# A change to a kernel

A Trainium2 kernel in raw Bass. Each change is traced through the code before it is run; then its result is given, and at the end why.

## The inputs

The reference program's inputs, by name, type and shape:

~~~text
x: float32 [128, 32, 256]
ctx_1024: float32 [128, 257, 256]
L0_xattn_Wq: float32 [256, 256]
L0_xattn_bq: float32 [256]
L0_xattn_Wk: float32 [256, 256]
L0_xattn_bk: float32 [256]
L0_xattn_Wv: float32 [256, 256]
L0_xattn_bv: float32 [256]
L0_xattn_Wo: float32 [256, 256]
L0_xattn_bo: float32 [256]
L0_attn_q_w: float32 [256, 256]
L0_attn_q_b: float32 [256]
L0_attn_k_w: float32 [256, 256]
L0_attn_k_b: float32 [256]
L0_attn_v_w: float32 [256, 256]
L0_attn_v_b: float32 [256]
L0_attn_o_w: float32 [256, 256]
L0_attn_o_b: float32 [256]
L0_attn_qn_scale: float32 [256]
L0_attn_kn_scale: float32 [256]
L0_ffn_gate_w: float32 [256, 8]
L0_ffn_gate_b: float32 [8]
L0_ffn_w1: float32 [8, 256, 1024]
L0_ffn_b1: float32 [8, 1024]
L0_ffn_w2: float32 [8, 1024, 256]
L0_ffn_b2: float32 [8, 256]
~~~

## The kernel

This version passes the check below. Parts that the changes do not touch are left out, as marked.

~~~python
from contextlib import ExitStack
import numpy as np
import concourse.bass as bass
from concourse import mybir
F32 = mybir.dt.float32
F32R = mybir.dt.float32r
BF16 = mybir.dt.bfloat16
I32 = mybir.dt.int32
ALU = mybir.AluOpType
ACT = mybir.ActivationFunctionType
AX = mybir.AxisListType
P = 128
B, L, D = 128, 32, 256
S = 257
SM = 256
H, HD = 16, 16
C = D // P
TB = P // L
T = B * L // P
HH = H // C
MT = H * L // P
# ... lines 22 to 27 stand in the diff
_at = 0
for _name, _n in (("ident", P), ("tri", P), ("ones", P), ("spread", 2 * P), ("diag", L), ("cos", HD), ("sin", HD),
                  ("even", 1), ("odd", 1), ("rank", E), ("token", 1), ("mhalf", 1), ("sentinel", 1)):
    CONST[_name] = (_at, _at + _n)
    _at += _n
NCONST = _at
def constants():
# ... lines 35 to 38 left out
    put("ident", np.eye(P))
    put("tri", p[:, None] <= p[None, :])
    put("ones", 1.0)
    put("spread", np.concatenate([(4 * m + p[:, None] // L) == p[None, :] // HD for m in range(2)], 1))
    put("diag", p[:, None] % L == np.arange(L)[None, :])
    inv_freq = 1.0 / np.float32(10000.0) ** (np.arange(0, HD, 2, dtype=np.float32) / HD)
    angle = (p % L).astype(np.float32)[:, None] * inv_freq[None, :].astype(np.float32)
# ... lines 46 to 51 left out
    put("token", (E * CAP + p)[:, None])
# ... lines 53 to 63 left out
def floor0(count):
    return max(count, 0)
def build(nc, a, out):
    ctx = ExitStack()
    with ctx:
        def sb(name, shape, dt=F32):
            return ctx.enter_context(nc.sbuf_tensor(name, shape, dt))
# ... lines 71 to 74 left out
        slots = nc.dram_tensor("slots", (E * CAP, ROW), F32, kind="Internal").ap()
# ... lines 76 to 90 left out
        lastT, nlast = sb("lastT", [P, C, B]), sb("nlast", [P, C, B])
# ... lines 92 to 96 left out
        qz = sb("qz", [P, 2, C, TB, 2, L])
        nmx, esum, rsum = sb("nmx", [P, MT]), sb("esum", [P, MT]), sb("rsum", [P, MT])
        prob = sb("prob", [P, MT, S])
        probT = sb("probT", [P, C, 2, HH * L])
# ... lines 101 to 110 left out
        row = sb("row", [P, ROW])
# ... lines 112 to 120 left out
        cumoh, pos = sb("cumoh", [P, E]), sb("pos", [P, 1])
        first, slot, off, kept, slotf = (sb(n, [P, 1]) for n in ("first", "slot", "off", "kept", "slotf"))
        sloti, sloti_a, sloti_z = (sb(n, [P, 1], I32) for n in ("sloti", "sloti_a", "sloti_z"))
        w1 = sb("w1", [P, 2, C, F])
        w2 = sb("w2", [P, 2, FT, D])
        ffb_rows = sb("ffb_rows", [E * (FT + C), P])
# ... lines 127 to 140 stand in the diff
        gather = ps("gather", [P, C, 2, P])
        sh_c = shared[:, 0:C * P].rearrange("p (c n) -> p c n", c=C)
        spare = score[:, 1, 0:C * P]
        spare2_c = score[:, 3, 0:C * P].rearrange("p (c n) -> p c n", c=C)
        spare_c = spare.rearrange("p (c n) -> p c n", c=C)
        counts = score[:, 3, C * P:C * P + E]
        sh_heads, k_heads, s_heads = (x[:, 0:H * (HD + 1)].rearrange("p (h d) -> p h d", d=HD + 1)
                                      for x in (shared, kps, score[:, 2, :]))
        A, Z = T - 2, T - 1
        half_c = score[:, 2, 0:C * P].rearrange("p (c n) -> p c n", c=C)
        last_c = vps[:, 0, :].rearrange("p (c n) -> p c n", c=C)
        halves2 = shared[:, 0:D], score[:, 2, 0:D]
        chunks = vps[:, 0, 0:P], spare[:, 0:P]
        row_z, x1b_z = ctxT[:, 0, 0].rearrange("p j s -> p (j s)"), ctxT[:, 0, 1, 0, 0:D]
        names = """const_in wq_in wkv_in weights_in bf_consts scaled zeroed last_in nlast_done bk_done vlast_done last_ps
            xq_in bq_in xr_in xn_stat xn_pow xn_done qt_ps xnT_done q_ps qT_done bq_done
            k_done k_evac v_done v_evac s_done max_done exp_done rsum_done norm_done
            pt_done pta_evac ptb_evac pv_done ext_step
            xrb_done o1_ps x1_step x1_done x1_pow y1_done sq_done rms_step rrms_done x1b_done y1t_ps
            qk_ps qk_done qkc_done qks_done rope_done v2_ps v2_done qkt_ps qkT_done qbd2_in s2_ps sig_flat
            pv2_ps ssum_step att2n_done at2_ps att2_done o2_ps x2_step x2_done x2_pow y2_done x2_out
            y2t_ps y2T_done g_ps route_step logit_done ex_done oh_done cum_ps pos_step cum_read seen_done pos_done
# ... lines 163 to 168 stand in the diff
        ctx_in = [sem("ctx_in0"), sem("ctx_in1")]
        block = ctx.enter_context(nc.Block())
        def settle(eng):
            eng.sem_inc(s["settled"], 1)
        def load_paired(eng, dst, src, done):
            for n in range(C):
                for e in range(C):
                    eng.dma_start(dst[:, n, e * P:(e + 1) * P].rearrange("p (m x) -> p m x", m=4),
                                  paired(src[n * P:(n + 1) * P, :])[:, e]).then_inc(s[done], 16)
# ... lines 178 to 190 left out
        def once(t, n=0):
            return t == n
# ... lines 193 to 195 left out
        def _(sp):
            def load_ctx(t, r):
                sp.wait_ge(s["ctx_parts"], floor0(TB * (t - 1) + 2 * r + 2))
                b = TB * t + 2 * r
                for c in range(C):
                    sp.dma_start(ctxT[:, r, c], a["ctxT"][c * P:(c + 1) * P, bass.ds(b, 2), :]).then_inc(ctx_in[r], 16)
            def load_x(dst, t, done):
                sp.dma_start(dst[:, :], a["x"][bass.ds(P * t, P), :]).then_inc(s[done], 16)
            def send_diag(src, dst, done):
                for h in range(HH):
                    sp.dma_start(dst(h), src(h)).then_inc(s[done], 16)
            load_x(xq, 0, "xq_in")
            load_ctx(0, 0)
            sp.dma_start(const[:, :], a["const"]).then_inc(s["const_in"], 16)
            load_paired(sp, wq, a["Wq"], "wq_in")
            load_ctx(0, 1)
            for m in range(4):
                sp.dma_start(b_q[32 * m:32 * m + 32, :], a["bq"][64 * m:64 * m + 64].rearrange("(e x) -> x e", e=C),
                             allow_slow_non_contiguous=True).then_inc(s["bq_in"], 16)
            load_ctx(1, 0)
            def load_weights():
                for dst, src in ((qn, "qn"), (kn, "kn")):
                    sp.dma_start(dst[:, :], a[src].rearrange("(c p) -> p c", c=C),
                                 allow_slow_non_contiguous=True).then_inc(s["weights_in"], 16)
                for dst, src in ((aqk[:, :, 0:D], "q_w"), (aqk[:, :, D:2 * D], "k_w"), (av[:], "v_w"), (wo[:], "Wo"),
                                 (ao[:], "o_w"), (gw[:], "gate_w")):
                    sp.dma_start(dst, a[src].rearrange("(c p) n -> p c n", c=C)).then_inc(s["weights_in"], 16)
                for dst, src in ((r_o[:, :], "bo"), (r_v2[:, :], "v_b"), (r_o2[:, :], "o_b"),
                                 (r_qk[:, 0:D], "q_b"), (r_qk[:, D:2 * D], "k_b"), (r_g[:, :], "gate_b")):
                    sp.dma_start(dst, a[src].partition_broadcast(P)).then_inc(s["weights_in"], 16)
            def load_experts():
                for r in range(2):
                    sp.dma_start(w1[:, r], a["w1"][r, :, :].rearrange("(c p) f -> p c f", c=C)).then_inc(s[f"w1_in{r}"], 16)
                    sp.dma_start(w2[:, r], a["w2"][r, :, :].rearrange("(t p) d -> p t d", t=FT)).then_inc(s[f"w2_in{r}"], 16)
                sp.dma_start(ffb_rows[0:E * FT, :], a["b1"].rearrange("e (t p) -> (e t) p", t=FT)).then_inc(s["ffb_in"], 16)
                sp.dma_start(ffb_rows[E * FT:E * (FT + C), :], a["b2"].rearrange("e (c p) -> (e c) p", c=C)
                             ).then_inc(s["ffb_in"], 16)
            def body(i, half):
                q, xa, s1, s2 = stages(i)
                if once(i):
                    sp.wait_ge(s["xn_done"], 1)
# ... lines 237 to 240 left out
                if norms_ahead(i):
                    sp.wait_ge(s["xn_done"], i + 2)
                    load_x(xq, i + 2, "xq_in")
                if once(i, 1):
                    sp.wait_ge(s["slots_init"], 2)
                    for n in range(E * CAP // P):
                        sp.dma_start(slots[n * P:(n + 1) * P, :], row[:, :]).then_inc(s["slots_zero"], 16)
                if s1 and xa:
                    sp.wait_ge(s["x1_done"], i)
# ... lines 250 to 252 left out
                if s1:
                    if once(i, 1):
                        sp.wait_ge(s["zeroed"], 1)
                    sp.wait_ge(s["qkT_done"], i)
# ... lines 257 to 260 left out
                if once(i, 2):
                    load_experts()
                if s2:
                    store_x2(i - 2, row)
            def store_x2(t, src):
                sp.wait_ge(s["x2_done"], t + 1)
                sp.dma_start(out[bass.ds(P * t, P), :], src[:, D:2 * D]).then_inc(s["x2_out"], 16)
            tiles(body)
# ... lines 269 to 286 stand in the diff
                    sp.wait_ge(s["eo_ps"], e + 1)
# ... lines 288 to 297 stand in the diff
            mm = nc.tensor.matmul
            def last_rows():
                pe.wait_ge(s["wv_in"], 16)
                pe.wait_ge(s["last_in"], 16)
                for c in range(C):
                    for n in range(C):
                        last = mm(gather[:, c, 0], wv[:, n, c * P:(c + 1) * P], lastT[:, n, :], start=n == 0, stop=n == C - 1)
                last.then_inc(s["last_ps"], 1)
            def transpose_queries(t):
                pe.wait_ge(s["xn_done"], t + 1)
                for c in range(C):
                    last = nc.tensor.transpose(sh_c[:, c], xn[:, c * P:(c + 1) * P], k["ident"])
                last.then_inc(s["qt_ps"], 1)
            def project_queries(t):
                pe.wait_ge(s["xnT_done"], t + 1)
                for c in range(C):
                    for n in range(C):
                        last = mm(sh_c[:, c], wq[:, n, c * P:(c + 1) * P], xnT[:, n, :], start=n == 0, stop=n == C - 1)
                last.then_inc(s["q_ps"], 1)
            def keys(t, r, c, lo=0, hi=6):
# ... lines 318 to 322 left out
                for n, x, y in steps[lo:hi]:
                    last = mm(kps[:, :], wk_p[:, x, n, c * P:(c + 1) * P],
# ... lines 325 to 328 left out
            def values(t, j):
                b = TB * t + j
                pe.wait_ge(s["v_evac"], b)
                for c in range(C):
                    for n in range(C):
                        for x, y in PASSES:
                            last = mm(vps[:, c, :], ctx_p[:, x, n, j, c * P:(c + 1) * P], wv_p[:, y, n, :],
                                      start=(n, x) == (0, LO), stop=(n, y) == (C - 1, LO))
                last.then_inc(s["v_done"], 1)
            def scores(t, j, half):
# ... lines 339 to 349 left out
                for e in range(C):
                    for m in range(MT):
                        rows = slice(32 * m, 32 * m + 32)
                        last = mm(score[64 * e:64 * e + 64, m, 0:S],
                                  qz[rows, half, e, j, :, :].rearrange("p h q -> p (h q)"),
                                  kT[rows, j // 2, e, j % 2, :], start=True, stop=True)
# ... lines 356 to 359 left out
            def transpose_probs(t, j, c):
                pe.wait_ge(s["norm_done"], 2 * (TB * t + j) + c + 1)
                for g in range(2):
                    for n in range(2):
                        at = n * HH * L + g * P
                        last = nc.tensor.transpose(score[:, 2 * c, at:at + P], prob[:, 2 * c + g, n * P:(n + 1) * P],
                                                   k["ident"])
                last.then_inc(s["pt_done"], 1)
            def weighted_values(t, j):
# ... lines 369 to 372 left out
                if j == 0:
                    pe.wait_ge(s["ext_step"], floor0(2 * t))
                for c in range(C):
                    pe.wait_ge(s["ptb_evac" if c else "pta_evac"], b + 1)
                    for g in range(4):
                        for n in range(2):
                            last = mm(gather[32 * g:32 * g + 32, c, :, j * L:(j + 1) * L],
                                      vv[:, b_slot(j), n, c * P + 32 * g:c * P + 32 * g + 32],
                                      probT[:, c, n, 2 * L * g:2 * L * (g + 1)].rearrange("p (h q) -> p h q", h=2),
                                      start=n == 0, stop=n == 1)
                last.then_inc(s["pv_done"], 1)
            def project_out(x, w, ready, count, done, to=shared):
                pe.wait_ge(s[ready], count)
                for c in range(C):
                    last = mm(to[:, 0:D], x[:, c, :], w[:, c, :], start=c == 0, stop=c == C - 1)
                last.then_inc(s[done], 1)
            def transpose_rows(x, ready, t, done, to):
                pe.wait_ge(s[ready], t + 1)
                for c in range(C):
                    last = nc.tensor.transpose(to[:, c], x[:, c * P:(c + 1) * P], k["ident"])
                last.then_inc(s[done], 1)
# ... lines 394 to 415 left out
                    last = nc.tensor.transpose(shared[:, c * P:(c + 1) * P], qk[:, c * P:(c + 1) * P], k["ident"])
# ... lines 417 to 424 left out
            def self_values(t, heads, to=shared, bank="shared", ends=(H - 1,)):
# ... lines 426 to 431 left out
                for h in heads:
                    for j in range(TB):
                        rows = slice(32 * j, 32 * j + 32)
# ... lines 435 to 443 left out
            def positions(t):
# ... lines 445 to 448 left out
                mm(counts, ones_bf[:, :], seen[:, :], start=False, stop=True).then_inc(s["cum_ps"], 1)
            reader = {"shared": ("const_in", 16), "kps": ("k_evac", C * B // 2)}
            def turn(sem_name, count, bank="shared"):
# ... lines 452 to 469 left out
            def body(i, half):
# ... lines 471 to 475 left out
                between = {
                    (0, 0): once(i) and (lambda: (pe.wait_ge(s["wparts_done"], C + 1), values(0, 0))),
# ... lines 478 to 519 left out
            def transpose_biases():
                pe.wait_ge(s["ffb_in"], 32)
                pe.wait_ge(s["v_evac"], B)
                n = E * (FT + C)
                nc.tensor.transpose(vps[:, 1, 0:n], ffb_rows[:, :], k["ident"][0:n, 0:n]).then_inc(s["ffb_ps"], 1)
            def transpose_half(c0, to, count):
                pe.wait_ge(s["rope_done"], count)
                for c in range(C):
                    last = nc.tensor.transpose(to[:, c], qk[:, (c0 + c) * P:(c0 + c + 1) * P], k["ident"])
                last.then_inc(s["qkt_ps"], 1)
            def transpose_chunk(x, c, ready, count, to, done):
                pe.wait_ge(s[ready], count)
                nc.tensor.transpose(to, x[:, c * P:(c + 1) * P], k["ident"]).then_inc(s[done], 1)
            def hold(n):
                for _ in range(n):
                    mm(score[:, 0, :], wk_p[:, HI, 0, 0:P], aqk_p[:, HI, 0, :], start=True, stop=True)
            def drain():
                turn("relu_done", A + 1, "kps")
                scores2(A, kps)
                transpose_biases()
                pe.wait_ge(s["pta_evac"], B)
                pe.wait_ge(s["ptb_evac"], B)
# ... lines 542 to 547 left out
                self_values(A, range(0, 6), kps, "kps")
                turn("qk_done", Z + 2)
                project_qk(Z)
                self_values(A, range(6, 11), kps, "kps")
                hold(HOLDS[1])
                transpose_half(0, half_c, Z + 1)
                self_values(A, range(11, H), kps, "kps")
                project_v2(Z, 0, 6)
                turn("qkT_done", Z + 1)
                transpose_half(C, sh_c, Z + 2)
# ... lines 558 to 561 left out
                for c in range(C):
                    for j in range(TB):
                        last = mm(halves2[c][32 * j:32 * j + 32, :], qkT[:, C + c, 32 * j:32 * j + 32],
# ... lines 565 to 568 left out
                turn("x2_step", 3 * A + 1, "kps")
                project_out(att2, ao, "att2_done", A + 1, "o2_ps", kps)
# ... lines 571 to 576 left out
                for c in range(C):
                    pe.wait_ge(s["att2_done"], Z + 1 + c)
                    last = mm(shared[:, 0:D], att2[:, c, :], ao[:, c, :], start=c == 0, stop=c == C - 1)
                last.then_inc(s["o2_ps"], 1)
                turn("logit_done", A + 1, "kps")
                gate(A, kps)
# ... lines 583 to 586 left out
                turn("logit_done", Z + 1)
                gate(Z)
                hold(HOLDS[6])
                pe.wait_ge(s["cum_read"], Z)
                positions(Z)
                hold(HOLDS[7])
# ... lines 593 to 628 stand in the diff
                    if f == 2 and before:
# ... lines 630 to 637 stand in the diff
                            pe.wait_ge(s["hid_done"], FT * e + f + 1)
                        last = mm(ops_[:, c, :], w2[:, r, f, c * P:(c + 1) * P], hid[:, f, :],
# ... lines 640 to 645 stand in the diff
                expert(i, 0)
                expert(i, 1)
            expert(E // 2 - 1, 0)
            expert(E // 2 - 1, 1, after=False)
            transpose_results(E - 1)
        @block.scalar
        def _(act):
# ... lines 653 to 658 left out
            def copy_rows(dst, src, ready, t, done):
                act.wait_ge(s[ready], t + 1)
                af(dst, src, ACT.Copy).then_inc(s[done], 1)
            def even_heads(dst, src, ready, count, done):
                act.wait_ge(s[ready], count)
                af(dst[:, :, :], src, ACT.Copy, scale=k["even"]).then_inc(s[done], 1)
            def queries(t, half):
                act.wait_ge(s["q_ps"], t + 1)
                act.wait_ge(s["s_done"], floor0(2 * TB * (t - 1)))
                for c in range(C):
                    for h, heads in ((0, "even"), (1, "odd")):
                        last = af(qz[:, half, c, :, h, :], sh_c[:, c].rearrange("p (j q) -> p j q", j=TB), ACT.Identity,
# ... lines 671 to 681 left out
            def keys(t, r, c):
                p = 2 * t + r
                act.wait_ge(s["k_done"], 2 * p + c + 1)
                act.wait_ge(s["s_done"], floor0(2 * (2 * p - 2)))
                af(kT[:, r, c, :, 0:SM], kps[:, :].rearrange("p (j s) -> p j s", j=2), ACT.Identity, bias=b_k[:, c:c + 1],
                   scale=1.0).then_inc(s["k_evac"], 1)
            def context_hi(t, j):
                b, r = TB * t + j, j // 2
                act.wait_ge(ctx_in[r], 16 * C * (t + 1))
                act.wait_ge(s["v_done"], floor0(b - TB + 1))
# ... lines 692 to 694 left out
            def values(t, j):
                b = TB * t + j
                act.wait_ge(s["v_done"], b + 1)
                act.wait_ge(s["pv_done"], floor0(b - 1))
                af(vv[:, j % 2], vps[:, :, :], ACT.Copy).then_inc(s["v_evac"], 1)
# ... lines 700 to 714 left out
            def sigmoid_tanh(t, at=shared):
# ... lines 716 to 725 left out
            def gate_exp(t):
                act.wait_ge(s["logit_done"], t + 1)
                act.wait_ge(s["route_step"], floor0(4 * t))
# ... lines 729 to 806 left out
            def copy_chunk(dst, src, ready, count, done):
                act.wait_ge(s[ready], count)
                af(dst, src, ACT.Copy).then_inc(s[done], 1)
            def drain():
# ... lines 811 to 815 left out
                af(ffb[:, :], vps[:, 1, 0:E * (FT + C)], ACT.Copy).then_inc(s["ffb_done"], 1)
# ... lines 817 to 838 left out
            hps = [score[:, m, 0:3 * CAP].rearrange("p (f n) -> p f n", f=3) for m in range(3)]
            af(gelu_table[:, :], k["ones"][:, 0:1], ACT.Gelu_apprx_tanh)
            act.wait_ge(s["ffb_done"], 1)
            def hidden(e):
                act.wait_ge(s["eo_ps"], e)
                for f in range(FT):
                    if f % 3 == 0:
                        act.wait_ge(s["h_ps"], 3 * e + f // 3 + 1)
                    af(hid[:, f, :], hps[f // 3][:, f % 3, :], ACT.Gelu_apprx_tanh,
                       bias=b1[:, bass.ds(e, 1), f:f + 1].rearrange("p a b -> p (a b)"), scale=1.0).then_inc(s["hid_done"], 1)
# ... lines 849 to 852 left out
        def _(dve):
            v = nc.vector
            def setup_scales():
                dve.wait_ge(s["weights_in"], 16 * 14)
                for c in range(C):
                    v.tensor_scalar(aqk[:, c, 0:D], aqk[:, c, 0:D], qn[:, c:c + 1], None, ALU.mult).then_inc(s["scaled"], 1)
# ... lines 859 to 866 left out
            def norm_x(t):
# ... lines 868 to 870 left out
                v.tensor_scalar(ve["q"][:, :], mv["q"][:, 1:2], 1e-5, None, ALU.add).then_inc(s["xn_stat"], 1)
# ... lines 872 to 918 left out
            def last_values():
                dve.wait_ge(s["last_ps"], 1)
                for c in range(C):
                    v.tensor_scalar(vlast[:, :, c, :], gather[:, c, 0].rearrange("p (t j) -> p t j", j=TB), b_v[:, c:c + 1], None,
                                    ALU.add).then_inc(s["vlast_done"], 1)
            def residual1(t):
# ... lines 925 to 927 left out
                v.tensor_tensor(x1[:, :], shared[:, 0:D], xr[:, :], ALU.add).then_inc(s["x1_step"], 1)
# ... lines 929 to 931 left out
            def residual1_mean(t):
# ... lines 933 to 936 left out
                v.tensor_scalar(ve["1"][:, :], mv["1"][:, 1:2], 1e-5, None, ALU.add).then_inc(s["x1_done"], 1)
# ... lines 938 to 949 left out
            def rope_products(t):
                dve.wait_ge(s["qk_done"], t + 1)
                v.tensor_tensor(qkc[:, :].rearrange("p (h d) -> p h d", d=HD), qk[:, :].rearrange("p (h d) -> p h d", d=HD),
                                k["cos"].unsqueeze(1).to_broadcast([P, 2 * H, HD]), ALU.mult).then_inc(s["qkc_done"], 1)
# ... lines 954 to 956 left out
            def rope_add(t):
                dve.wait_ge(s["qkc_done"], t + 1)
                dve.wait_ge(s["qks_done"], t + 1)
                v.tensor_tensor(qk[:, :], qkc[:, :], qks[:, :], ALU.add).then_inc(s["rope_done"], 1)
            def evac_v2(t):
                dve.wait_ge(s["v2_ps"], t + 1)
                v.tensor_tensor(v2a[:, :, 0:HD], spare.rearrange("p (h d) -> p h d", d=HD),
                                r_v2[:, :].rearrange("p (h d) -> p h d", d=HD), ALU.add).then_inc(s["v2_done"], 1)
            def sigmoid_product(t):
                dve.wait_ge(s["sneg_exp"], t + 1)
                dve.wait_ge(s["tabs_done"], t + 1)
                v.scalar_tensor_tensor(th[:, :], tabs[:, :], 1.0, sneg[:, :], ALU.add, ALU.mult).then_inc(s["sig_flat"], 1)
            def inverse2(t, at=sh_heads):
                dve.wait_ge(s["pv2_ps"], t + 1)
                v.tensor_scalar(ssum[:, :], at[:, :, HD], 2e-8, None, ALU.add).then_inc(s["ssum_step"], 1)
                dve.wait_ge(s["ssum_step"], 2 * t + 1)
                v.reciprocal(rsum2[:, :], ssum[:, :]).then_inc(s["ssum_step"], 1)
            def weigh2(t, at=sh_heads):
                dve.wait_ge(s["ssum_step"], 2 * t + 2)
                dve.wait_ge(s["at2_ps"], t)
                v.tensor_tensor(att2n[:, :].rearrange("p (h d) -> p h d", d=HD), at[:, :, 0:HD],
                                rsum2[:, :].unsqueeze(2).to_broadcast([P, H, HD]), ALU.mult).then_inc(s["att2n_done"], 1)
            def residual2(t, at=shared, row=row):
                dve.wait_ge(s["o2_ps"], t + 1)
                if once(t):
                    dve.wait_ge(s["slots_zero"], 16 * (E * CAP // P))
# ... lines 983 to 987 left out
                v.tensor_tensor(row[:, D:2 * D], at[:, 0:D], x1b[:, :] if t < Z else x1b_z, ALU.add).then_inc(s["x2_step"], 1)
# ... lines 989 to 991 left out
            def residual2_mean(t):
# ... lines 993 to 996 left out
                v.tensor_scalar(ve["2"][:, :], mv["2"][:, 1:2], 1e-5, None, ALU.add).then_inc(s["x2_done"], 1)
# ... lines 998 to 1001 left out
            def logits(t, at=shared):
                dve.wait_ge(s["g_ps"], t + 1)
                dve.wait_ge(s["ex_done"], t)
                v.tensor_tensor(logit[:, :], at[:, 0:E], r_g[:, :], ALU.add).then_inc(s["route_step"], 1)
# ... lines 1006 to 1020 left out
            def position(t):
                dve.wait_ge(s["cum_ps"], t + 1)
                dve.wait_ge(s["oh_done"], t + 1)
                v.tensor_tensor(cumoh[:, :], counts, oh[:, :], ALU.mult).then_inc(s["cum_read"], 1)
                v.tensor_tensor(seen[:, :], seen[:, :], oh[:, :], ALU.add).then_inc(s["seen_done"], 1)
                dve.wait_ge(s["cum_read"], t + 1)
                v.tensor_reduce(pos[:, :], cumoh[:, :], AX.X, ALU.add).then_inc(s["pos_done"], 1)
# ... lines 1028 to 1031 left out
            v.tensor_scalar(nlast[:, :, :], lastT[:, :, :], -1.0, None, ALU.mult).then_inc(s["nlast_done"], 1)
# ... lines 1033 to 1041 left out
            for h, heads in ((0, "even"), (1, "odd")):
                v.tensor_scalar(b_qz[:, :, h], b_q[:, :], k[heads], None, ALU.mult).then_inc(s["bq_done"], 1)
# ... lines 1044 to 1054 left out
            def setup_constants():
# ... lines 1056 to 1061 left out
                v.tensor_copy(row[:, 2 * D + 1:ROW], k["sentinel"]).then_inc(s["slots_init"], 1)
# ... lines 1063 to 1153 left out
            def rotate_half(g):
# ... lines 1155 to 1172 left out
                v.tensor_tensor(half(qk, g), half(qkc, g), half(qks, g), ALU.add).then_inc(s["rope_done"], 1)
            def query_blocks():
                dve.wait_ge(s["qkt_ps"], T)
                dve.wait_ge(s["s2_ps"], A + 1)
                for h in range(BUILD, HH):
                    r = slice(32 * (h // 2), 32 * (h // 2) + 32)
                    v.tensor_scalar(qbd2[r, :, h, :], half_c[r], k["odd" if h % 2 else "even"][r], None, ALU.mult
                                    ).then_inc(s["qbd_dve"], 1)
                dve.wait_ge(s["qkt_ps"], T + 1)
                v.tensor_copy(qkT[:, C:2 * C, :], sh_c).then_inc(s["qkT_done"], 1)
            def sigmoid_parts():
                dve.wait_ge(s["s2_ps"], T)
                dve.wait_ge(s["sig_flat"], Z)
                for c in (1, 0):
                    dve.wait_ge(s["th_done"], Z + 1 - c)
                    v.tensor_scalar(sneg[:, c * D:(c + 1) * D], halves2[c], -1.0, 0.0, ALU.mult, ALU.max
# ... lines 1189 to 1191 left out
                v.scalar_tensor_tensor(tabs[:, :], th[:, :], -1.0, th[:, :], ALU.mult, ALU.max).then_inc(s["tabs_done"], 1)
                dve.wait_ge(s["sneg_exp"], T)
                dve.wait_ge(s["tabs_done"], T)
                v.scalar_tensor_tensor(th[:, :], tabs[:, :], 1.0, sneg[:, :], ALU.add, ALU.mult).then_inc(s["sig_flat"], 1)
            def weigh_half(c):
                h = slice(HH * c, HH * (c + 1))
                at, x = 2 * Z + 2 * c, (sh_heads, s_heads)[c]
                dve.wait_ge(s["pv2_ps"], T + c)
                v.tensor_scalar(ssum[:, h], x[:, h, HD], 2e-8, None, ALU.add).then_inc(s["ssum_step"], 1)
# ... lines 1201 to 1204 left out
                v.tensor_tensor(att2n[:, c * P:(c + 1) * P].rearrange("p (h d) -> p h d", d=HD), x[:, h, 0:HD],
                                rsum2[:, h].unsqueeze(2).to_broadcast([P, HH, HD]), ALU.mult).then_inc(s["att2n_done"], 1)
            def slot_base(t, row):
# ... lines 1208 to 1210 left out
                v.tensor_scalar(row[:, 2 * D + 1:ROW].bitcast(I32), k["token"], float(P * t - E * CAP), None, ALU.add
                                ).then_inc(s["sloti_done"], 1)
                v.tensor_scalar(slotf[:, :], top[:, :], -float(CAP), float(E * CAP - 1 - P * t), ALU.mult, ALU.add
# ... lines 1214 to 1216 left out
            def slot_number(t, to):
# ... lines 1218 to 1220 left out
                v.tensor_tensor(off[:, :], first[:, :], pos[:, :], ALU.add).then_inc(s["sloti_done"], 1)
                dve.wait_ge(s["sloti_done"], n + 4)
                v.scalar_tensor_tensor(kept[:, :], pos[:, :], float(CAP), off[:, :], ALU.is_le, ALU.mult
                                       ).then_inc(s["sloti_done"], 1)
                dve.wait_ge(s["sloti_done"], n + 5)
                v.scalar_tensor_tensor(to[:, :], kept[:, :], float(P * t), k["token"], ALU.add, ALU.add
                                       ).then_inc(s["sloti_done"], 1)
            def drain():
# ... lines 1229 to 1244 left out
                residual2(A, kps)
# ... lines 1246 to 1250 left out
                residual2(Z, shared, row_z)
                residual2_stats(Z, row_z)
                residual2_mean(Z)
                logits(A, kps)
# ... lines 1255 to 1260 left out
                logits(Z)
                choose(Z)
                slot_base(Z, row_z)
                gate_weight(Z, row_z)
                position(Z)
# ... lines 1266 to 1297 stand in the diff
                for r in range(2):
                    expert(i, r)
            expert(E // 2 - 1, 0)
            expert(E // 2 - 1, 1, after=False)
        @block.gpsimd
        def _(pool):
            g = nc.gpsimd
            def power(n, ready, count, t, done):
                pool.wait_ge(s[ready], count)
                g.tensor_tensor(rstd[n][:, :], ve[n][:, :], k["mhalf"], ALU.pow).then_inc(s[done], 1)
            def residual_bias(t):
                pool.wait_ge(s["xr_in"], 16 * (t + 1))
                g.tensor_tensor(xr[:, :], xr[:, :], r_o[:, :], ALU.add).then_inc(s["xrb_done"], 1)
            def rms(t):
                pool.wait_ge(s["sq_done"], t + 1)
                settle(pool)
                g.tensor_scalar(mse[:, :], msq[:, :], 1e-8, None, ALU.add).then_inc(s["rms_step"], 1)
                pool.wait_ge(s["rms_step"], t + 1)
                g.tensor_tensor(rrms[:, :], mse[:, :], k["mhalf"], ALU.pow).then_inc(s["rrms_done"], 1)
            def residual_bias2(t):
                pool.wait_ge(s["y1_done"], t + 1)
                pool.wait_ge(s["x2_step"], floor0(3 * (t - 1) + 1))
                g.tensor_tensor(x1b[:, :], x1[:, :], r_o2[:, :], ALU.add).then_inc(s["x1b_done"], 1)
            def slot_numbers(t):
                pool.wait_ge(s["top_done"], t + 1)
                settle(pool)
                g.tensor_scalar(first[:, :], top[:, :], -float(CAP), float(E * CAP - 1 - P * t), ALU.mult, ALU.add
                                ).then_inc(s["slot_step"], 1)
                g.tensor_scalar(slotf[:, :], k["token"], float(P * t - E * CAP), None, ALU.add).then_inc(s["slot_step"], 1)
                pool.wait_ge(s["slot_step"], 7 * t + 2)
                g.tensor_copy(row[:, 2 * D + 1:ROW].bitcast(I32), slotf[:, :]).then_inc(s["slot_step"], 1)
# ... lines 1329 to 1331 left out
                g.tensor_tensor(off[:, :], slot[:, :], pos[:, :], ALU.add).then_inc(s["slot_step"], 1)
                pool.wait_ge(s["slot_step"], 7 * t + 5)
                settle(pool)
                g.tensor_scalar(kept[:, :], pos[:, :], float(CAP), off[:, 0:1], ALU.is_le, ALU.mult).then_inc(s["slot_step"], 1)
                pool.wait_ge(s["slot_step"], 7 * t + 6)
                g.tensor_tensor(slotf[:, :], kept[:, :], k["token"], ALU.add).then_inc(s["slot_step"], 1)
                pool.wait_ge(s["slot_step"], 7 * t + 7)
                pool.wait_ge(s["sent"], 16 * t)
                settle(pool)
                g.tensor_scalar(sloti[:, :], slotf[:, :], float(P * t), None, ALU.add).then_inc(s["slot_done"], 1)
                pool.wait_ge(s["slot_done"], t + 1)
            def send(t, sloti=sloti, row=row):
                if once(t):
                    pool.wait_ge(s["slots_zero"], 16 * (E * CAP // P))
                pool.wait_ge(s["y2_done"], t + 1)
                pool.wait_ge(s["route_step"], 4 * (t + 1))
                settle(pool)
                g.indirect_dma_start(out=slots, out_offset=bass.IndirectOffsetOnAxis(sloti[:, 0:1], 0), in_=row[:, :],
                                     in_offset=None, bounds_check=E * CAP - 1, oob_is_err=False).then_inc(s["sent"], 16)
# ... lines 1351 to 1357 left out
            def body(i, half):
                q, xa, s1, s2 = stages(i)
                t1, t2 = i - 1, i - 2
                if once(i):
                    power("q", "xn_stat", 6, 1, "xn_pow")
                if once(i, 1):
# ... lines 1364 to 1377 left out
            def drain():
# ... lines 1379 to 1382 left out
                pool.wait_ge(s["ctx_parts"], B)
                g.tensor_tensor(x1b_z, x1[:, :], r_o2[:, :], ALU.add).then_inc(s["x1b_done"], 1)
                send(A - 1)
                power("2", "x2_done", A + 1, A, "x2_pow")
                power("2", "x2_done", Z + 1, Z, "x2_pow")
                pool.wait_ge(s["sloti_done"], 6)
                send(A, sloti_a)
                pool.wait_ge(s["sloti_done"], 12)
# ... lines 1391 to 1405 stand in the diff
           L0_ffn_w2, L0_ffn_b2):
    import concourse.bacc as bacc
    from concourse.bass_utils import run_bass_kernel_spmd
    ctxT = np.asarray(ctx_1024).transpose(2, 0, 1)
    arrays = {
        "x": np.asarray(x).reshape(B * L, D), "ctxT": ctxT, "lastT": ctxT[:, :, S - 1], "const": constants(),
# ... lines 1412 to 1417 left out
        "w1": L0_ffn_w1, "b1": L0_ffn_b1, "w2": L0_ffn_w2, "b2": L0_ffn_b2,
# ... lines 1419 to 1423 left out
    out = nc.dram_tensor("out", (B * L, D), F32, kind="ExternalOutput").ap()
    build(nc, aps, out)
    r = run_bass_kernel_spmd(nc, [{"in_" + n: v for n, v in arrays.items()}], core_ids=[0])
    return r.results[0]["out"].reshape(B, L, D)
~~~

## The check

Each version is built for the chip and then run in the instruction-level simulator with its race detector on. The run must end, and the outputs must be finite and agree with the reference within bounds. A version can fail by a data race, a semaphore race, a deadlock, NaN or inf, wrong values, a read of memory that it has not written, or a refusal by the build. The simulator fills memory that was never written with NaN and refuses most reads of bytes that still belong to an earlier tile.

## Change 1, to the kernel above

~~~diff
--- before.py
+++ after.py
@@ -22,6 +22,7 @@
 E, CAP, F = 8, 160, 1024
 FT = F // P
 CR = CAP - P
+GROUP = P // CR
 ROW = 2 * D + 2
 SCALE = 1.0 / np.sqrt(HD)
 CONST = {}
@@ -127,14 +128,14 @@
         ffb = sb("ffb", [P, E * (FT + C)])
         b1 = ffb[:, 0:E * FT].rearrange("p (e t) -> p e t", e=E)
         b2 = ffb[:, E * FT:E * (FT + C)].rearrange("p (e c) -> p e c", e=E)
-        y_a, y_b = sb("y_a", [P, 2, D]), sb("y_b", [CR, 2, D])
-        x_a, x_b = sb("x_a", [P, 2, ROW - D]), sb("x_b", [CR, 2, ROW - D])
+        y_a, y_b = sb("y_a", [P, 2, D]), sb("y_b", [P, 2, D])
+        x_a, x_b = sb("x_a", [P, 2, ROW - D]), sb("x_b", [P, 2, ROW - D])
         gelu_table = sb("gelu_table", [P, 1])
         table = sb("table", [P, 2])
-        disp = sb("disp", [P, C, CAP])
+        disp = sb("disp", [P, E, C, CAP])
         hid = sb("hid", [P, FT, CAP])
-        eo = sb("eo", [P, C, CAP])
-        fa, fb = sb("fa", [P, 2, D]), sb("fb", [CR, 2, D])
+        eo, eo_rest = sb("eo", [P, C, P]), sb("eo_rest", [P, C, P])
+        fa, fb = sb("fa", [P, 2, D]), sb("fb", [P, 2, D])
         score = ps("score", [P, MT, 512])
         kps, vps = ps("kps", [P, 2 * SM]), ps("vps", [P, C, D])
         shared = ps("shared", [P, 512])
@@ -163,6 +164,7 @@
             slot_step slot_done sent slots_init slots_zero top_done qbd_act qbd_dve sloti_done table_in
             th_done relu_done tabs_done sneg_exp
             y_in0 y_in1 x_in0 x_in1 w1_in0 w1_in1 w2_in0 w2_in1 ffb_in ffb_ps ffb_done wk_in wv_in dt_ps dt_evac h_ps hid_done eo_ps eo_done et_ps fin_done fin_out0 fin_out1
+            y_rest0 y_rest1 x_rest0 x_rest1 rest_ps rest_done et_rest rest_fin rest_out eo_rest
             wparts_hi wparts_done ctx_hi ctx_parts y1T_hi y1T_parts
             settled""".split()
         s = {n: sem(n) for n in names}
@@ -269,18 +271,25 @@
             store_x2(A, row)
             store_x2(Z, row_z)
             sp.wait_ge(s["sent"], 16 * T)
-            def load_rows(e, r, a_, b_, columns, done):
-                sp.dma_start(a_[:, r, :], slots[bass.ds(CAP * e, P), columns]).then_inc(s[f"{done}{r}"], 16)
-                sp.dma_start(b_[:, r, :], slots[bass.ds(CAP * e + P, CR), columns]).then_inc(s[f"{done}{r}"], 16)
+            def load_rows(e, r, dst, columns, done):
+                sp.dma_start(dst[:, r, :], slots[bass.ds(CAP * e, P), columns]).then_inc(s[f"{done}{r}"], 16)
+            def load_rest(g, dst, columns, done):
+                for m in range(GROUP):
+                    e = GROUP * g + m
+                    sp.dma_start(dst[CR * m:CR * (m + 1), g, :], slots[CAP * e + P:CAP * (e + 1), columns]).then_inc(s[f"{done}{g}"], 16)
+            load_rows(0, 0, y_a, slice(0, D), "y_in")
+            load_rest(0, y_b, slice(0, D), "y_rest")
+            load_rows(1, 1, y_a, slice(0, D), "y_in")
             for r in range(2):
-                load_rows(r, r, y_a, y_b, slice(0, D), "y_in")
-            for r in range(2):
-                load_rows(r, r, x_a, x_b, slice(D, ROW), "x_in")
+                load_rows(r, r, x_a, slice(D, ROW), "x_in")
+            load_rest(1, y_b, slice(0, D), "y_rest")
+            for g in range(2):
+                load_rest(g, x_b, slice(D, ROW), "x_rest")
             for i in range(0, E // 2 - 1):
                 for r in range(2):
                     e = 2 * i + r
                     sp.wait_ge(s["dt_ps"], e + 1)
-                    load_rows(e + 2, r, y_a, y_b, slice(0, D), "y_in")
+                    load_rows(e + 2, r, y_a, slice(0, D), "y_in")
                     sp.wait_ge(s["h_ps"], 3 * e + 3)
                     sp.dma_start(w1[:, r], a["w1"][bass.ds(e + 2, 1), :, :].rearrange("a (c p) f -> p (a c) f", c=C)
                                  ).then_inc(s[f"w1_in{r}"], 16)
@@ -288,10 +297,11 @@
                     settle(sp)
                     sp.dma_start(w2[:, r], a["w2"][bass.ds(e + 2, 1), :, :].rearrange("a (t p) d -> p (a t) d", t=FT)
                                  ).then_inc(s[f"w2_in{r}"], 16)
-                    sp.wait_ge(s[f"fin_out{r}"], 32 * i + 32)
-                    load_rows(e + 2, r, x_a, x_b, slice(D, ROW), "x_in")
+                    sp.wait_ge(s[f"fin_out{r}"], 16 * i + 16)
+                    load_rows(e + 2, r, x_a, slice(D, ROW), "x_in")
             for r in range(2):
-                sp.wait_ge(s[f"fin_out{r}"], 32 * (E // 2))
+                sp.wait_ge(s[f"fin_out{r}"], 16 * (E // 2))
+            sp.wait_ge(s["rest_out"], 32)
             sp.wait_ge(s["x2_out"], 16 * T)
         @block.tensor
         def _(pe):
@@ -593,36 +603,44 @@
             tiles(body)
             drain()
             hps = [score[:, m, 0:3 * CAP].rearrange("p (f n) -> p f n", f=3) for m in range(3)]
-            dps = shared[:, 0:C * CAP].rearrange("p (c n) -> p c n", c=C)
+            dps, rps = sh_c, gather[:, :, 0, :]
             ops_ = score[:, 3, 0:C * CAP].rearrange("p (c n) -> p c n", c=C)
             turn("dt_evac", 0)
             def transpose_dispatched(i, r):
                 e = 2 * i + r
-                pe.wait_ge(s[f"y_in{r}"], 32 * (i + 1))
+                pe.wait_ge(s[f"y_in{r}"], 16 * (i + 1))
                 pe.wait_ge(s["dt_evac"], e)
                 for c in range(C):
-                    nc.tensor.transpose(dps[:, c, 0:P], y_a[:, r, c * P:(c + 1) * P], k["ident"])
-                    last = nc.tensor.transpose(dps[:, c, P:CAP], y_b[:, r, c * P:(c + 1) * P],
-                                               k["ident"][0:CR, 0:CR])
+                    last = nc.tensor.transpose(dps[:, c], y_a[:, r, c * P:(c + 1) * P], k["ident"])
                 last.then_inc(s["dt_ps"], 1)
+            def transpose_rest(g):
+                pe.wait_ge(s[f"y_rest{g}"], 16 * GROUP)
+                for c in range(C):
+                    last = nc.tensor.transpose(rps[:, c], y_b[:, g, c * P:(c + 1) * P], k["ident"])
+                last.then_inc(s["rest_ps"], 1)
             def transpose_results(e):
                 pe.wait_ge(s["eo_done"], e + 1)
                 pe.wait_ge(s["fin_done"], e)
                 if once(e):
                     pe.wait_ge(s["ffb_done"], 1)
                 for c in range(C):
-                    nc.tensor.transpose(kps[:, c * P:(c + 1) * P], eo[:, c, 0:P], k["ident"])
-                    last = nc.tensor.transpose(vps[0:CR, 0, c * P:(c + 1) * P], eo[:, c, P:CAP], k["ident"])
+                    last = nc.tensor.transpose(kps[:, c * P:(c + 1) * P], eo[:, c, :], k["ident"])
                 last.then_inc(s["et_ps"], 1)
+                if e % GROUP == GROUP - 1:
+                    pe.wait_ge(s["eo_rest"], e + 1)
+                    for c in range(C):
+                        last = nc.tensor.transpose(vps[:, 0, c * P:(c + 1) * P], eo_rest[:, c, :], k["ident"])
+                    last.then_inc(s["et_rest"], 1)
             def expert(i, r, before=True, after=True):
                 e = 2 * i + r
                 pe.wait_ge(s["dt_evac"], e + 1)
+                pe.wait_ge(s["rest_done"], e // GROUP + 1)
                 pe.wait_ge(s[f"w1_in{r}"], 16 * (i + 1))
                 for f in range(FT):
                     if f % 3 == 0:
                         pe.wait_ge(s["hid_done"], floor0(FT * (e - 1) + min(f + 3, FT)))
                     for c in range(C):
-                        last = mm(hps[f // 3][:, f % 3, :], w1[:, r, c, f * P:(f + 1) * P], disp[:, c, :],
+                        last = mm(hps[f // 3][:, f % 3, :], w1[:, r, c, f * P:(f + 1) * P], disp[:, e, c, :],
                                   start=c == 0, stop=c == C - 1)
                     if f % 3 == 2 or f == FT - 1:
                         last.then_inc(s["h_ps"], 1)
@@ -630,8 +648,10 @@
                         transpose_results(e - 1)
                 if after:
                     transpose_dispatched(i + (r + 1) // 2, (r + 1) % 2)
+                if once(e, 1):
+                    transpose_rest(1)
                 pe.wait_ge(s[f"w2_in{r}"], 16 * (i + 1))
-                pe.wait_ge(s["eo_done"], e)
+                pe.wait_ge(s["eo_rest"], e)
                 for c in range(C):
                     for f in range(FT):
                         if c == 0:
@@ -640,6 +660,7 @@
                                   start=f == 0, stop=f == FT - 1)
                 last.then_inc(s["eo_ps"], 1)
             transpose_dispatched(0, 0)
+            transpose_rest(0)
             expert(0, 0, before=False)
             expert(0, 1)
             for i in range(1, E // 2 - 1):
@@ -1266,32 +1287,48 @@
                 slot_number(Z, sloti_z)
             tiles(body)
             drain()
-            dps = shared[:, 0:C * CAP]
             ops_ = score[:, 3, 0:C * CAP].rearrange("p (c n) -> p c n", c=C)
             def dispatched(e):
                 dve.wait_ge(s["dt_ps"], e + 1)
-                dve.wait_ge(s["h_ps"], floor0(3 * e))
-                v.tensor_copy(disp[:, :, :].rearrange("p c n -> p (c n)"), dps).then_inc(s["dt_evac"], 1)
+                v.tensor_copy(disp[:, e, :, 0:P], sh_c).then_inc(s["dt_evac"], 1)
+            def rest_dispatched(g):
+                dve.wait_ge(s["rest_ps"], g + 1)
+                for c in range(C):
+                    last = v.tensor_copy(disp[:, GROUP * g:GROUP * (g + 1), c, P:CAP],
+                                         gather[:, c, 0, :].rearrange("p (m n) -> p m n", m=GROUP))
+                last.then_inc(s["rest_done"], 1)
             def expert(i, r, after=True):
                 e = 2 * i + r
+                g = e // GROUP
                 if after:
                     dispatched(e + 1)
+                if once(e, 1):
+                    rest_dispatched(1)
                 dve.wait_ge(s["eo_ps"], e + 1)
                 dve.wait_ge(s["et_ps"], e)
-                for c in range(C):
-                    last = v.tensor_scalar(eo[:, c, :], ops_[:, c, :], b2_of(e, c), None, ALU.add)
+                dve.wait_ge(s["et_rest"], g)
+                for c in range(C):
+                    last = v.tensor_scalar(eo[:, c, :], ops_[:, c, 0:P], b2_of(e, c), None, ALU.add)
                 last.then_inc(s["eo_done"], 1)
+                m = e % GROUP
+                for c in range(C):
+                    last = v.tensor_scalar(eo_rest[:, c, CR * m:CR * (m + 1)], ops_[:, c, P:CAP], b2_of(e, c), None, ALU.add)
+                last.then_inc(s["eo_rest"], 1)
                 dve.wait_ge(s["et_ps"], e + 1)
-                dve.wait_ge(s[f"x_in{r}"], 32 * (i + 1))
-                dve.wait_ge(s[f"fin_out{r}"], 32 * i)
+                dve.wait_ge(s[f"x_in{r}"], 16 * (i + 1))
+                dve.wait_ge(s[f"fin_out{r}"], 16 * i)
                 v.scalar_tensor_tensor(fa[:, r, :], kps[:, 0:D], x_a[:, r, D:D + 1], x_a[:, r, 0:D],
-                                       ALU.mult, ALU.add)
-                v.scalar_tensor_tensor(fb[:, r, :], vps[0:CR, 0, :], x_b[:, r, D:D + 1], x_b[:, r, 0:D],
                                        ALU.mult, ALU.add).then_inc(s["fin_done"], 1)
+                if e % GROUP == GROUP - 1:
+                    dve.wait_ge(s["et_rest"], g + 1)
+                    dve.wait_ge(s[f"x_rest{g}"], 16 * GROUP)
+                    v.scalar_tensor_tensor(fb[:, g, :], vps[:, 0, :], x_b[:, g, D:D + 1], x_b[:, g, 0:D],
+                                           ALU.mult, ALU.add).then_inc(s["rest_fin"], 1)
             def b2_of(e, c):
                 return b2[:, bass.ds(e, 1), c:c + 1].rearrange("p a b -> p (a b)")
             dve.wait_ge(s["ffb_done"], 1)
             dispatched(0)
+            rest_dispatched(0)
             for r in range(2):
                 expert(0, r)
             for i in range(1, E // 2 - 1):
@@ -1391,15 +1428,17 @@
                 send(Z, sloti_z, row_z)
             tiles(body)
             drain()
-            for i in range(0, E // 2):
-                for r in range(2):
-                    pool.wait_ge(s["fin_done"], 2 * i + r + 1)
-                    settle(pool)
-                    for rows, res in ((x_a, fa), (x_b, fb)):
-                        g.indirect_dma_start(out=out, out_offset=bass.IndirectOffsetOnAxis(
-                                                 rows[:, r, D + 1:D + 2].bitcast(I32), 0),
-                                             in_=res[:, r, :], in_offset=None, bounds_check=B * L - 1, oob_is_err=False
-                                             ).then_inc(s[f"fin_out{r}"], 16)
+            def add_rows(rows, res, r, done):
+                settle(pool)
+                g.indirect_dma_start(out=out, out_offset=bass.IndirectOffsetOnAxis(rows[:, r, D + 1:D + 2].bitcast(I32), 0),
+                                     in_=res[:, r, :], in_offset=None, bounds_check=B * L - 1, oob_is_err=False
+                                     ).then_inc(s[done], 16)
+            for e in range(E):
+                pool.wait_ge(s["fin_done"], e + 1)
+                add_rows(x_a, fa, e % 2, f"fin_out{e % 2}")
+                if e % GROUP == GROUP - 1:
+                    pool.wait_ge(s["rest_fin"], e // GROUP + 1)
+                    add_rows(x_b, fb, e // GROUP, "rest_out")
 def kernel(x, ctx_1024, L0_xattn_Wq, L0_xattn_bq, L0_xattn_Wk, L0_xattn_bk, L0_xattn_Wv, L0_xattn_bv, L0_xattn_Wo,
            L0_xattn_bo, L0_attn_q_w, L0_attn_q_b, L0_attn_k_w, L0_attn_k_b, L0_attn_v_w, L0_attn_v_b, L0_attn_o_w,
            L0_attn_o_b, L0_attn_qn_scale, L0_attn_kn_scale, L0_ffn_gate_w, L0_ffn_gate_b, L0_ffn_w1, L0_ffn_b1,
~~~

### Trace

1. Hunks in order.
 - Constants: GROUP = 128 // 32 = 4.
 - Buffers: y_b, x_b, fb widen from 32 to 128 partitions. disp gains an expert axis. eo splits into eo and eo_rest, each [P, 2, 128].
 - Semaphores: ten added, y_rest0 to eo_rest.
 - SP: load_rows makes one DMA per expert. load_rest makes four 32-row DMAs per group. The fin_out waits halve, and rest_out 32 is awaited.
 - PE: dps = sh_c, rps = gather[:, :, 0, :]. transpose_rest, rest_done, a grouped transpose into vps and an eo_rest wait are added.
 - DVE: dispatched loses its h_ps wait. rest_dispatched, eo_rest writes and a grouped fb are added.
 - Pool: one scatter per expert plus one per group.

2. Space and names. disp grows from 1280 to 8*2*160*4 = 10240 bytes. eo goes from 1280 to 2048 bytes in two tiles. The widened tiles keep their bytes per partition, since an allocation takes all 128 partitions. Growth is 9728 bytes, and the total cannot be formed because many allocations are left out. The printed semaphore names stay under the 256 on the core that the Trainium skill's overview gives, of which some are reserved. The string "eo_rest" names both a tensor and a semaphore. They are reached through different objects, the variable and s[...]; how the builder treats the repeated string is not printed.

3. SP loads. load_rest(0) covers e = 0..3: `slots[CAP * e + P:CAP * (e + 1)]` is rows 128..159, 288..319, 448..479, 608..639, into partitions 0, 32, 64, 96. Group 1 ends with rows 1248..1279, inside 1280. All follow `sp.wait_ge(s["sent"], 16 * T)`. Could four DMAs on one semaphore release a reader early? The reader waits for 16 * GROUP = 64, the sum of all four, and nothing else increments it. x_rest is the same. y_a[:, 0] is loaded for e = 0 (y_in0 = 16), then again only after dt_ps >= 1, and the PE asks for 32 at i = 1. Partial counts cannot mix there.

4. Gather bank. gather is 2*2*128*4 = 2048 bytes, one bank. Does any attention reader still use it at transpose_rest(0)? That waits y_rest0 = 64, which follows the completed sends of all tiles. Their rows derive from the evacuated attention results, so the old readers are finished. transpose_rest(1) overwrites it at e == 1: the PE passed `pe.wait_ge(s["rest_done"], e // GROUP + 1)` at expert 0, which requires both copies of rest_dispatched(0). Reader and writer are separated.

5. disp. Expert e reads disp[:, e, c, 0:160]. Columns 0:128 come from dispatched(e), dt_evac e+1. Columns 128:160 come from rest_dispatched(e // 4): gather[:, c, 0] viewed [P, 4, 32] into disp[:, 4g:4g+4, c, 128:160], also [P, 4, 32]. Partition block m of y_b becomes transposed columns 32m..32m+31, so the slice belongs to expert 4g+m. For e = 4..7 the wait is rest_done 2. Was the removed h_ps wait protecting something else? It guarded reuse of a single disp; each slice is now written once. The shared bank is still guarded by `pe.wait_ge(s["dt_evac"], e)`.

6. First trips for deadlock. PE: dispatched(0), rest(0), then expert 0 waits dt_evac 1 and rest_done 1, which the DVE supplies by dispatched(0), rest_dispatched(0). Expert 0 then transposes y of expert 1, and the DVE's expert 0 starts with dispatched(1). PE expert 1: transpose_results(0), dispatched(2), rest(1), then the outputs. DVE expert 1: dispatched(2), rest_dispatched(1), then eo_ps 2. The orders agree, and y_rest1 was issued before any SP loop wait.

7. ops_ reuse. The PE waits eo_rest >= e before writing score bank 3. eo_rest is incremented after eo_done in the DVE's program, on its last read of ops_ for e-1, so it covers both pairs of reads. At e = 0 it is 0, at e = 7 it is 7.

8. eo and eo_rest reuse. At e = 4 the DVE waits et_ps 4 and et_rest 1. The group transpose runs in transpose_results(3), called inside PE expert 4 at f == 2, before eo_ps 5. It waits eo_rest 4, given by DVE expert 3 just after eo_done 4, before that expert waits for anything from this transpose. At that point m = 0..3 have filled columns 0..127 of both chunks. No cycle. Expert 7 is served by the final transpose_results(E - 1).

9. vps and kps. kps for e is written after fin_done e, so the preceding fa read is complete. fin_done now rides on fa, once per expert. vps is written for group 0 at e = 3 and for group 1 at e = 7. Is the DVE's fb read of group 0 finished before the second write? The PE waits eo_done 8 and fin_done 7, both from DVE instructions later in its strict FIFO queue (the Trainium skill's tensor engine page), well past fb of e = 3. The vps ffb read by ACT is closed by ffb_done at transpose_results(0).

10. DVE operands. fb has one PSUM input, vps[:, 0, :] of [P, 256], with x_b scalars and data in SBUF starting at partition 0. This keeps to the PSUM page's limit of one PSUM tensor input. tensor_scalar takes ops_[:, c, 128:160], 32 columns, into eo_rest[:, c, 32m:32m+32]. The transposes are 128 by 128 fp32 into fp32 PSUM. Shapes agree.

11. Scatter and reload. Pool for e: fin_done e+1, then x_a / fa. At e = 3: rest_fin 1, then x_b[:, 0], fb[:, 0], whose index column landed because fb waited x_rest0 = 64. fin_out{r} rises 16 per expert. SP reloads x_a after 16*i + 16, and the DVE rewrites fa after 16*i. Two scatters on one fin_out never overlap, since e+2's fin_done needs the earlier count. fb[:, g] and x_b[:, g] are used once. rest_out reaches 32 and is awaited once. Index column D+1 is slots column 2D+1, the token. In the gpsimd block g stays nc.gpsimd because add_rows takes r.

12. SP middle trip, e = 3: SP waits fin_out1 >= 32, which needs et_ps 4 from PE expert 4. That expert needs y_in0 48 and w1_in0 48, both issued at SP's e = 2. It proceeds. At the last trip, e = 5, the needed loads for expert 6 were issued at e = 4.

13. Output rows. Stores of x2 to out and the scatters meet in DRAM as before; the diff adds no earlier scatter than one behind fin_done 1. The rest rows are scattered later than before. Their order against x2_out is not fixed by a newly removed line.

14. Weighing. No counter, shape or reuse was found broken. The riskiest new access is the second use of vps and eo_rest across groups, closed by `dve.wait_ge(s["et_rest"], g)` and the eo_rest and fin_done waits in transpose_results. Residual risk is the unformed SBUF total and the repeated name. A pass is expected.

Verdict before the run: it passes the check (chance of passing: 85 in 100).

### Result

The version passed the check.

## Why change 1 passed

A near version failed with a semaphore race:

~~~text
SemaphoreRace: PE (I-13197) waits for semaphore $220 y_rest >= 64, which can be met by SP (I-756) (incremented it to 16), SP (I-757) (incremented it to 32), SP (I-758) (incremented it to 48), SP (I-759) (incremented it to 64) and also by SP (I-758) (incremented it to 48), SP (I-759) (incremented it to 64), SP (I-763) (incremented it to 80), SP (I-764) (incremented it to 96): on hardware the wait may pass after either.
~~~

From that version to this one:

~~~diff
--- before.py
+++ after.py
@@ -165,5 +165,5 @@
             th_done relu_done tabs_done sneg_exp
             y_in0 y_in1 x_in0 x_in1 w1_in0 w1_in1 w2_in0 w2_in1 ffb_in ffb_ps ffb_done wk_in wv_in dt_ps dt_evac h_ps hid_done eo_ps eo_done et_ps fin_done fin_out0 fin_out1
-            y_rest x_rest rest_ps rest_done et_rest rest_fin rest_out eo_rest
+            y_rest0 y_rest1 x_rest0 x_rest1 rest_ps rest_done et_rest rest_fin rest_out eo_rest
             wparts_hi wparts_done ctx_hi ctx_parts y1T_hi y1T_parts
             settled""".split()
@@ -277,5 +277,5 @@
                 for m in range(GROUP):
                     e = GROUP * g + m
-                    sp.dma_start(dst[CR * m:CR * (m + 1), g, :], slots[CAP * e + P:CAP * (e + 1), columns]).then_inc(s[done], 16)
+                    sp.dma_start(dst[CR * m:CR * (m + 1), g, :], slots[CAP * e + P:CAP * (e + 1), columns]).then_inc(s[f"{done}{g}"], 16)
             load_rows(0, 0, y_a, slice(0, D), "y_in")
             load_rest(0, y_b, slice(0, D), "y_rest")
@@ -615,5 +615,5 @@
                 last.then_inc(s["dt_ps"], 1)
             def transpose_rest(g):
-                pe.wait_ge(s["y_rest"], 16 * GROUP * (g + 1))
+                pe.wait_ge(s[f"y_rest{g}"], 16 * GROUP)
                 for c in range(C):
                     last = nc.tensor.transpose(rps[:, c], y_b[:, g, c * P:(c + 1) * P], k["ident"])
@@ -1322,5 +1322,5 @@
                 if e % GROUP == GROUP - 1:
                     dve.wait_ge(s["et_rest"], g + 1)
-                    dve.wait_ge(s["x_rest"], 16 * GROUP * (g + 1))
+                    dve.wait_ge(s[f"x_rest{g}"], 16 * GROUP)
                     v.scalar_tensor_tensor(fb[:, g, :], vps[:, 0, :], x_b[:, g, D:D + 1], x_b[:, g, 0:D],
                                            ALU.mult, ALU.add).then_inc(s["rest_fin"], 1)
~~~

The easiest place to break was the rest-row load. `load_rest` issues four DMAs per group, and `load_rest(0, ...)` and `load_rest(1, ...)` for `y_b` are issued with no wait on the first group between them.

The near version put both groups on one `y_rest`. PE waited for `16 * GROUP * (g + 1)`, which is 64 for group 0. The message names I-756 to I-759 as one set of increments, and I-758, I-759, I-763, I-764 as another that also meets 64. I-763 and I-764 are, by issue order, the first two group 1 loads. So PE could transpose `y_b[:, 0]` before all four 32-row blocks had landed.

The passing version increments `s[f"{done}{g}"]` and waits on `s[f"y_rest{g}"]` for `16 * GROUP`. Only four DMAs touch that semaphore, so 64 is their full sum.

The rule is in the message and in the Trainium skill's DMA page: in-flight DMAs that share a semaphore can fill each other's count, and only the full count means landed. That page reports stale data from this on trn2, so the near version's fault is a chip hazard too; its own chip result is not run. `x_rest` had the same form; a race on it alone is not run.

The trace in hindsight. The forecast was right. Step 3 decided it: the wait is 64, "the sum of all four, and nothing else increments it", which is what the near version lacked. It did not say that the two groups are in flight together, the reason for the split.

The counts recompute: growth 9728 bytes, `fin_out1` 32 at e = 3, `y_in0` 48 for expert 4.

The result settles step 2's doubts about space and the repeated `eo_rest` name for the build. Step 4's account of the old `gather` readers and step 13's remark on `x2_out` rest on left-out lines. Step 2's semaphore margin counts only printed names.

To carry over. When a change splits a load into several DMAs and prefetches the next group with no wait between, check that each group waited for separately has its own semaphore and that the wait equals the sum of everything issued on it that is ordered neither after the wait nor after the increments the wait counts.
